# A change to a kernel

A Trainium2 kernel in Tile for eight cores. Each change is traced through the code before it is run; then its result is given, and at the end why.

## The inputs

From the reference program:

~~~python
kernel_name = 'mk_adaln_d1_jaxref_r8_867e32'
_drawn_inputs = setup_float32
def setup_float32(seed: int=0):
    np.random.seed(seed)
    _w = jnp.asarray
    def _L0_attn_setup():
        import jax, jax.numpy as jnp
        import numpy as np
        import math
        D_MODEL = 128
        NUM_HEADS = 16
        D_K = D_MODEL // NUM_HEADS
        B, S = (2, 256)
        def _linear_weight(key, out_f, in_f):
            return jax.random.normal(key, (out_f, in_f), jnp.float32) * math.sqrt(2.0 / in_f)
        key = jax.random.key(0)
        ks = jax.random.split(key, 5)
        x = jax.random.normal(ks[0], (B, S, D_MODEL), jnp.float32)
        return {'x': x, 'Wq': _linear_weight(ks[1], D_MODEL, D_MODEL), 'bq': jnp.zeros((D_MODEL,), jnp.float32), 'Wk': _linear_weight(ks[2], D_MODEL, D_MODEL), 'bk': jnp.zeros((D_MODEL,), jnp.float32), 'Wv': _linear_weight(ks[3], D_MODEL, D_MODEL), 'bv': jnp.zeros((D_MODEL,), jnp.float32), 'Wo': _linear_weight(ks[4], D_MODEL, D_MODEL), 'bo': jnp.zeros((D_MODEL,), jnp.float32)}
    _L0_attn_in = _L0_attn_setup()
    def _L0_ffn_setup():
        import jax, jax.numpy as jnp
        import numpy as np
        B, T, E = (2, 256, 128)
        NEXP, TOPK, INTER = (8, 2, 176)
        key = jax.random.key(0)
        ks = jax.random.split(key, 5)
        s = 0.02
        return {'x': jax.random.normal(ks[0], (B, T, E), dtype=jnp.float32), 'gate_w': jax.random.normal(ks[1], (NEXP, E), dtype=jnp.float32) * s, 'wg': jax.random.normal(ks[2], (NEXP, INTER, E), dtype=jnp.float32) * s, 'wu': jax.random.normal(ks[3], (NEXP, INTER, E), dtype=jnp.float32) * s, 'wd': jax.random.normal(ks[4], (NEXP, E, INTER), dtype=jnp.float32) * s}
    _L0_ffn_in = _L0_ffn_setup()
    _L0_c = _w((lambda *s: np.random.randn(*s).astype(np.float32) * 0.05)(16, 128))
    _L0_wmod = _w((lambda *s: np.random.randn(*s).astype(np.float32) * 0.05)(128, 6 * 128) * 128 ** (-0.5))
    _d = {'L0_attn_x': _L0_attn_in['x'], 'L0_attn_Wq': _L0_attn_in['Wq'], 'L0_attn_bq': _L0_attn_in['bq'], 'L0_attn_Wk': _L0_attn_in['Wk'], 'L0_attn_bk': _L0_attn_in['bk'], 'L0_attn_Wv': _L0_attn_in['Wv'], 'L0_attn_bv': _L0_attn_in['bv'], 'L0_attn_Wo': _L0_attn_in['Wo'], 'L0_attn_bo': _L0_attn_in['bo'], 'L0_ffn_gate_w': _L0_ffn_in['gate_w'], 'L0_ffn_wg': _L0_ffn_in['wg'], 'L0_ffn_wu': _L0_ffn_in['wu'], 'L0_ffn_wd': _L0_ffn_in['wd'], 'L0_c': _L0_c, 'L0_wmod': _L0_wmod}
    _x0 = _d['L0_attn_x']
    _d['L0_attn_x'] = jax.random.normal(jax.random.fold_in(jax.random.key(0), 1), (16, 512, 128), dtype=_x0.dtype)
    del _x0
    return _d
def setup_float32(seed=0):
    import zlib
    import numpy as np
    out = dict(_drawn_inputs(seed))
    spreads = {'L0_attn_bq': (0.0, 0.687),
     'L0_attn_bk': (0.0, 0.8),
     'L0_attn_bv': (0.0, 0.1),
     'L0_attn_bo': (0.0, 0.327)}
    factors = {'L0_ffn_gate_w': 8.0, 'L0_ffn_wg': 8.0, 'L0_ffn_wu': 8.0, 'L0_ffn_wd': 8.0}
    for name, (base, spread) in spreads.items():
        noise = np.random.default_rng([zlib.crc32(name.encode()), seed]).standard_normal(out[name].shape)
        drawn = base * np.exp(spread * noise) if base else spread * noise
        out[name] = jnp.asarray(drawn.astype(out[name].dtype))
    for name, factor in factors.items():
        out[name] = (out[name] * factor).astype(out[name].dtype)
    return out
def setup_inputs():
    return {k: jnp.asarray(v).astype(jnp.bfloat16) for k, v in setup_float32(0).items()}
~~~

## The kernel

This version passes the check below.

~~~python
import concourse.tile as tile
import concourse.bass as bass
from concourse import mybir
from concourse.masks import make_identity
BF = mybir.dt.bfloat16
F32 = mybir.dt.float32
ACTF = mybir.ActivationFunctionType
ALU = mybir.AluOpType
D = 128
NH = 16
DK = 8
NE = 8
INTER = 176
NI = NE * INTER
NCH = NI // 128
EPS = 1e-5
SCALE = 8.0 ** -0.5
NDV = 6
CORES = ("core_a", "core_b", "hbm")
def input_shard_spec():
    return {
        "L0_attn_x": (CORES, None, None),
        "L0_c": (CORES, None),
    }
def kernel(tc, ins, outs):
    nc = tc.nc
    out = outs[0]
    x, c = ins["L0_attn_x"], ins["L0_c"]
    groups = [list(range(8))]
    with (
        tc.sbuf_pool(name="const", bufs=1) as cp,
        tc.sbuf_pool(name="work", bufs=2) as wp,
        tc.sbuf_pool(name="ffn", bufs=3) as fp,
        tc.sbuf_pool(name="probs", bufs=4) as pp,
        tc.psum_pool(name="ps_s", bufs=4) as ps_s,
        tc.psum_pool(name="ps_pv", bufs=1) as ps_pv,
        tc.psum_pool(name="ps_m", bufs=3) as ps_m,
        tc.manual_schedule(),
    ):
        x_sb = cp.tile([128, 2, 4, D], BF, name="x_sb")
        xv = x[:, :, :].rearrange("b (p j) d -> p b j d", p=128)
        cT = cp.tile([128, 2], BF, name="cT")
        wq_sb = cp.tile([128, D], BF, name="wq_sb")
        wk_sb = cp.tile([128, D], BF, name="wk_sb")
        wv_sb = cp.tile([128, D], BF, name="wv_sb")
        wo_sb = cp.tile([128, D], BF, name="wo_sb")
        wmod_sb = cp.tile([128, 6 * D], BF, name="wmod_sb")
        bqk = cp.tile([128, 2], BF, name="bqk")
        bvT = cp.tile([128, 1], BF, name="bvT")
        boT = cp.tile([128, 1], BF, name="boT")
        wg_sb = cp.tile([128, NCH, D], BF, name="wg_sb")
        wu_sb = cp.tile([128, NCH, D], BF, name="wu_sb")
        wd_sb = cp.tile([128, NE, INTER], BF, name="wd_sb")
        gw_sb = cp.tile([NE, D], BF, name="gw_sb")
        nc.sync.dma_start(out=x_sb[:, 0], in_=xv[:, 0])
        nc.scalar.dma_start(out=cT[:], in_=c[:, :].rearrange("b d -> d b"))
        nc.scalar.dma_start(out=wmod_sb[:], in_=ins["L0_wmod"][:, :])
        nc.sync.dma_start(out=wk_sb[:], in_=ins["L0_attn_Wk"][:, :])
        nc.sync.dma_start(out=wq_sb[:], in_=ins["L0_attn_Wq"][:, :])
        nc.sync.dma_start(out=wv_sb[:], in_=ins["L0_attn_Wv"][:, :])
        nc.sync.dma_start(out=bqk[:, 1:2], in_=ins["L0_attn_bk"][:].unsqueeze(1))
        nc.sync.dma_start(out=bqk[:, 0:1], in_=ins["L0_attn_bq"][:].unsqueeze(1))
        nc.sync.dma_start(out=bvT[:], in_=ins["L0_attn_bv"][:].unsqueeze(1))
        nc.sync.dma_start(out=x_sb[:, 1], in_=xv[:, 1])
        nc.sync.dma_start(out=wg_sb[:], in_=ins["L0_ffn_wg"][:, :, :].flatten_outer_dims().rearrange("(p k) d -> p k d", p=128))
        nc.sync.dma_start(out=wu_sb[:], in_=ins["L0_ffn_wu"][:, :, :].flatten_outer_dims().rearrange("(p k) d -> p k d", p=128))
        nc.sync.dma_start(out=wo_sb[:], in_=ins["L0_attn_Wo"][:, :])
        nc.sync.dma_start(out=boT[:], in_=ins["L0_attn_bo"][:].unsqueeze(1))
        nc.sync.dma_start(out=wd_sb[:], in_=ins["L0_ffn_wd"][:, :, :].rearrange("e o i -> o e i"))
        nc.sync.dma_start(out=gw_sb[:], in_=ins["L0_ffn_gate_w"][:, :])
        def psm(shape=(128, 512), dt=F32):
            return ps_m.tile(list(shape), dt, name="m", tag="m")
        wz = cp.tile([128, 512], BF, name="wz")
        nc.vector.memset(wz[:], 0.0)
        tl = cp.tile([128, 1], F32, name="tl")
        nc.scalar.activation(tl[:], wz[:, 0:1], ACTF.Tanh)
        nhalf = cp.tile([128, 8], F32, name="nhalf")
        nc.vector.memset(nhalf[:], -0.5)
        id_f = cp.tile([128, 128], F32, name="id_f")
        make_identity(nc, id_f[:])
        id_b = cp.tile([128, 128], BF, name="id_b")
        nc.gpsimd.tensor_copy(id_b[:], id_f[:])
        hmask = cp.tile([128, NH], F32, name="hmask")
        nc.vector.tensor_reduce(hmask[:], id_f[:].rearrange("p (h d) -> p h d", h=NH), mybir.AxisListType.X, ALU.add)
        Vaug = cp.tile([128, 2, 4, NH, DK + 1], BF, name="Vaug")
        KM = [cp.tile([128, NH, 512], BF, name=f"KM{b}") for b in range(2)]
        QT = cp.tile([128, 2, 512], BF, name="QT")
        KT = cp.tile([128, 2, 512], BF, name="KT")
        warm_ps = ps_pv.tile([128, 512], F32, name="pv", tag="pv")
        def warm(n):
            for _ in range(n):
                nc.tensor.matmul(warm_ps[:], lhsT=wz[:, 0:128], rhs=wz[:], start=True, stop=True, skip_group_check=True)
        warm(6)
        def ln_stats(src4, n, name):
            st = wp.tile([128, n, 6], F32, name=name + "_st")
            mv = wp.tile([128, n, 2], F32, name=name + "_mv")
            rs = wp.tile([128, n], F32, name=name + "_rs")
            for j0 in range(0, n, 2):
                j1 = min(j0 + 2, n)
                for j in range(j0, j1):
                    nc.vector.bn_stats(out=st[:, j], in_=src4[:, j])
                for j in range(j0, j1):
                    nc.vector.bn_aggr(out=mv[:, j], in_=st[:, j])
                nc.vector.tensor_scalar_add(rs[:, j0:j1], mv[:, j0:j1, 1], EPS)
                nc.gpsimd.tensor_tensor(rs[:, j0:j1], rs[:, j0:j1], nhalf[:, j0:j1], ALU.pow)
            return mv, rs
        def ln_apply(src4, n, mv, rs, name, eng):
            z = wp.tile([128, n, D], F32, name=name + "_z")
            for j in range(n):
                eng.tensor_scalar(z[:, j], src4[:, j], mv[:, j, 0:1], rs[:, j:j + 1], ALU.subtract, ALU.mult)
            return z
        mvrs0 = ln_stats(x_sb[:, 0], 4, "ln1")
        c_t = cp.tile([128, 2], F32, name="c_t")
        nc.scalar.activation(c_t[:], cT[:], ACTF.Tanh, scale=0.5)
        wmod_f = cp.tile([128, 6 * D], F32, name="wmod_f")
        nc.scalar.copy(wmod_f[:, 0:256], wmod_sb[:, 0:256])
        silT = cp.tile([128, 2], F32, name="silT")
        nc.vector.scalar_tensor_tensor(silT[:], c_t[:], 1.0, cT[:], ALU.add, ALU.mult)
        nc.vector.tensor_scalar_mul(silT[:], silT[:], 0.5)
        nc.gpsimd.tensor_copy(wmod_f[:, 256:], wmod_sb[:, 256:])
        nc.gpsimd.memset(KM[0][:, NDV:].bitcast(F32), 0.0)
        nc.gpsimd.memset(Vaug[:, :, :, :, DK:DK + 1], 1.0)
        modT = cp.tile([128, 4, 2], F32, name="modT")
        def mod_mm(js):
            ps = psm()
            for k, j in enumerate(js):
                nc.tensor.matmul(ps[:, 2 * k:2 * k + 2], lhsT=wmod_f[:, j * D:(j + 1) * D], rhs=silT[:], start=True, stop=True, skip_group_check=True)
            return ps
        wqkvT = cp.tile([128, 3, D], BF, name="wqkvT")
        ps = psm([128, 3, 128], BF)
        for i, w in ((1, wk_sb), (0, wq_sb), (2, wv_sb)):
            nc.tensor.transpose(ps[:, i], w[:], id_b[:])
        nc.scalar.copy(wqkvT[:], ps[:])
        pm = mod_mm((0, 1))
        warm(1)
        mv0, rs0 = mvrs0
        z0 = wp.tile([128, 4, D], F32, name="ln1_z")
        nb0 = cp.tile([128, 4], F32, name="nb0")
        for j0 in (0, 2):
            nc.vector.scalar_tensor_tensor(nb0[:, j0:j0 + 2], mv0[:, j0:j0 + 2, 0], -1.0, rs0[:, j0:j0 + 2], ALU.mult, ALU.mult)
            nc.vector.tensor_scalar(z0[:, j0], x_sb[:, 0, j0], mv0[:, j0, 0:1], rs0[:, j0:j0 + 1], ALU.subtract, ALU.mult)
            nc.scalar.activation(z0[:, j0 + 1], x_sb[:, 0, j0 + 1], ACTF.Identity, bias=nb0[:, j0 + 1:j0 + 2], scale=rs0[:, j0 + 1:j0 + 2])
        nc.vector.tensor_copy(modT[:, 0], pm[:, 0:2])
        nc.vector.tensor_scalar_add(modT[:, 1], pm[:, 2:4], 1.0)
        def zT_of(z, n):
            ps = psm()
            for j in range(n):
                nc.tensor.transpose(ps[:, j * 128:(j + 1) * 128], z[:, j], id_f[:])
            return ps
        def km(h, c0=0, c1=512):
            nc.vector.tensor_scalar_mul(KM[0][:, h, c0:c1], KT[:, 0, c0:c1], hmask[:, h:h + 1])
        def km_dma(b, h):
            nc.sync.dma_start(out=KM[b][DK * h:DK * h + DK, h], in_=KT[DK * h:DK * h + DK, b])
        def v_proj(b, hT):
            ps = psm()
            for j in range(4):
                nc.tensor.matmul(ps[:, j * 128:(j + 1) * 128], lhsT=hT[:, j * 128:(j + 1) * 128], rhs=wqkvT[:, 2], start=True, stop=True, skip_group_check=True)
            (nc.scalar.copy if b == 0 else nc.vector.tensor_copy)(
                Vaug[:, b, :, :, 0:DK], ps[:].rearrange("p (j h d) -> p j h d", j=4, h=NH))
        def bank():
            return ps_s.tile([128, 512], F32, name="S", tag="S")
        zb = [bank(), bank()]
        for j in range(4):
            nc.tensor.transpose(zb[j // 2][:, (j % 2) * 128:(j % 2) * 128 + 128], z0[:, j], id_f[:])
        hT0 = wp.tile([128, 512], BF, name="hT")
        nc.scalar.activation(hT0[:, 0:256], zb[0][:, 0:256], ACTF.Identity, bias=modT[:, 0, 0:1], scale=modT[:, 1, 0:1])
        nc.vector.tensor_scalar(hT0[:, 256:512], zb[1][:, 0:256], modT[:, 1, 0:1], modT[:, 0, 0:1], ALU.mult, ALU.add)
        pm2 = mod_mm((3, 4, 2, 5))
        kb = [bank(), psm()]
        qb = [bank(), psm()]
        for c in range(2):
            nc.tensor.matmul(kb[c][:, 0:256], lhsT=wqkvT[:, 1], rhs=hT0[:, c * 256:c * 256 + 256], start=True, stop=True, skip_group_check=True)
            nc.tensor.matmul(qb[c][:, 0:256], lhsT=wqkvT[:, 0], rhs=hT0[:, c * 256:c * 256 + 256], start=True, stop=True, skip_group_check=True)
        nc.scalar.activation(KT[:, 0, 0:256], kb[0][:, 0:256], ACTF.Identity, bias=bqk[:, 1:2])
        nc.vector.tensor_scalar_add(QT[:, 0, 0:256], qb[0][:, 0:256], bqk[:, 0:1])
        nc.scalar.activation(KT[:, 0, 256:512], kb[1][:, 0:256], ACTF.Identity, bias=bqk[:, 1:2])
        km(0, 0, 256)
        km(0, 256, 512)
        v_proj(0, hT0)
        for h in range(1, NDV):
            km(h)
        for h in range(NDV, NH):
            km_dma(0, h)
        nc.vector.tensor_scalar_add(QT[:, 0, 256:512], qb[1][:, 0:256], bqk[:, 0:1])
        for c in range(4):
            nc.gpsimd.memset(KM[1][:, 4 * c:4 * c + 4].bitcast(F32), 0.0)
        def place(chunk, u):
            n_kt = 4 // chunk[2]
            per = 4 // n_kt
            return u // per, n_kt * (u % per), n_kt, chunk[2] * 128
        def qk(chunk, u):
            b, j0, nj = chunk
            h, k0, n_kt, W = place(chunk, u)
            S = bank()
            for ki in range(n_kt):
                nc.tensor.matmul(
                    S[:, ki * W:(ki + 1) * W], lhsT=KM[b][:, h, (k0 + ki) * 128:(k0 + ki + 1) * 128],
                    rhs=QT[:, b, j0 * 128:j0 * 128 + W], start=True, stop=True, skip_group_check=True)
            return S
        def exp(S):
            P = pp.tile([128, 512], BF, name="P", tag="P")
            nc.scalar.activation(P[:], S[:], ACTF.Exp, scale=SCALE)
            return P
        def pvmm(chunk, u, P, pv):
            b, j0, nj = chunk
            h, k0, n_kt, W = place(chunk, u)
            for ki in range(n_kt):
                for j in range(nj):
                    nc.tensor.matmul(pv[:, j, h], lhsT=P[:, ki * W + j * 128:ki * W + (j + 1) * 128], rhs=Vaug[:, b, k0 + ki, h],
                                     start=(u == 0 and ki == 0 and j == 0), stop=(k0 + ki == 3), skip_group_check=True)
        def normalise(chunk, pv):
            nj = chunk[2]
            rec = wp.tile([128, nj, NH], F32, name="rec", tag="rec")
            nc.vector.reciprocal(rec[:], pv[:, :, :, DK])
            O = wp.tile([128, nj, D], BF, name="O", tag="O")
            nc.vector.tensor_tensor(O[:].rearrange("p j (h d) -> p j h d", h=NH), pv[:, :, :, 0:DK],
                                    rec[:].unsqueeze(3).to_broadcast([128, nj, NH, DK]), ALU.mult)
            return O
        def qkv1():
            mv, rs = ln_stats(x_sb[:, 1], 4, "ln1")
            yield 2
            z = ln_apply(x_sb[:, 1], 4, mv, rs, "ln1", nc.vector)
            yield 1.5
            ps = psm()
            for j in range(4):
                nc.tensor.transpose(ps[:, j * 128:(j + 1) * 128], z[:, j], id_f[:])
            hT = wp.tile([128, 512], BF, name="hT")
            nc.vector.tensor_scalar(hT[:], ps[:], modT[:, 1, 1:2], modT[:, 0, 1:2], ALU.mult, ALU.add)
            yield 1.5
            for i, dst in ((1, KT), (0, QT)):
                ps = psm()
                nc.tensor.matmul(ps[:], lhsT=wqkvT[:, i], rhs=hT[:], start=True, stop=True)
                nc.vector.tensor_scalar_add(dst[:, 1], ps[:], bqk[:, i:i + 1])
                if i == 1:
                    for h in range(NH):
                        km_dma(1, h)
                yield 1
            v_proj(1, hT)
            yield 1
        W_ = {}
        def weights():
            nc.vector.tensor_copy(modT[:, 2], pm2[:, 0:2])
            nc.vector.tensor_scalar_add(modT[:, 3], pm2[:, 2:4], 1.0)
            graw = cp.tile([128, 4], F32, name="graw")
            nc.vector.tensor_copy(graw[:], pm2[:, 4:8])
            gabs = cp.tile([128, 4], F32, name="gabs")
            nc.vector.scalar_tensor_tensor(gabs[:], graw[:], -1.0, graw[:], ALU.mult, ALU.max)
            nc.vector.tensor_scalar_max(gabs[:], gabs[:], 0.25)
            gsg = cp.tile([128, 4], F32, name="gsg")
            nc.vector.tensor_scalar(gsg[:], graw[:], 0.0, 2.0, ALU.is_ge, ALU.mult)
            gcl = cp.tile([128, 4], F32, name="gcl")
            nc.vector.scalar_tensor_tensor(gcl[:], gsg[:], -1.0, gabs[:], ALU.add, ALU.mult)
            yield 1
            W_["wgT"] = cp.tile([128, NCH, 128], BF, name="wgT")
            W_["wuT"] = cp.tile([128, NCH, 128], BF, name="wuT")
            for nm, src in (("wgT", wg_sb), ("wuT", wu_sb)):
                for k0 in range(0, NCH, 4):
                    n = min(4, NCH - k0)
                    ps = psm([128, 4, 128], BF)
                    for k in range(n):
                        nc.tensor.transpose(ps[:, k], src[:, k0 + k], id_b[:])
                    nc.vector.tensor_copy(W_[nm][:, k0:k0 + n], ps[:, 0:n])
                    yield 0.8
            wos = cp.tile([128, 2, 128], BF, name="wos")
            for b in range(2):
                nc.vector.tensor_scalar_mul(wos[:, b], wo_sb[:], gcl[:, b:b + 1])
            yield 1
            W_["woT"] = woT = cp.tile([128, 2, 128], BF, name="woT")
            ps = psm([128, 2, 128], BF)
            for b in range(2):
                nc.tensor.transpose(ps[:, b], wos[:, b], id_b[:])
            nc.vector.tensor_copy(woT[:], ps[:])
            W_["xr"] = xr = cp.tile([128, 2, 4, D], F32, name="xr")
            yield 1
            ps = psm()
            for b in range(2):
                nc.tensor.matmul(ps[:, b:b + 1], lhsT=woT[:, b], rhs=bvT[:], start=True, stop=True, skip_group_check=True)
            gbo = cp.tile([128, 2], F32, name="gbo")
            nc.vector.scalar_tensor_tensor(gbo[:], gcl[:, 0:2], boT[:, 0:1], ps[:, 0:2], ALU.mult, ALU.add)
            gbx = cp.tile([128, 2, 128], F32, name="gbx")
            for b in range(2):
                nc.gpsimd.tensor_copy(gbx[:, b], gbo[:, b:b + 1].to_broadcast([128, 128]))
            yield 1.5
            ps = psm([128, 2, 128])
            for b in range(2):
                nc.tensor.transpose(ps[:, b], gbx[:, b], id_f[:])
            gbr = cp.tile([128, 2, 128], F32, name="gbr")
            nc.vector.tensor_copy(gbr[:], ps[:])
            for b in range(2):
                nc.gpsimd.tensor_tensor(xr[:, b], x_sb[:, b], gbr[:, b:b + 1].to_broadcast([128, 4, D]), ALU.add)
            yield 1
            ps = psm([128, 8], BF)
            nc.tensor.transpose(ps[:], gw_sb[:], id_b[0:8, 0:8])
            W_["gwT"] = cp.tile([128, NE], F32, name="gwT")
            nc.vector.tensor_copy(W_["gwT"][:], ps[:])
            W_["wdT"] = cp.tile([128, 2, NCH, 128], BF, name="wdT")
            W_["gcl"] = gcl
            yield from down_weights(0)
        def down_weights(b):
            wds = cp.tile([128, NI], BF, name=f"wds{b}")
            nc.vector.tensor_scalar_mul(wds[:], wd_sb[:].rearrange("p e i -> p (e i)"), W_["gcl"][:, 2 + b:3 + b])
            wdv = wds[:].rearrange("p (q k) -> p k q", k=NCH)
            yield 1.2
            for k0 in range(0, NCH, 4):
                n = min(4, NCH - k0)
                ps = psm([128, 4, 128], BF)
                for k in range(n):
                    nc.tensor.transpose(ps[:, k], wdv[:, k0 + k], id_b[:])
                nc.vector.tensor_copy(W_["wdT"][:, b, k0:k0 + n], ps[:, 0:n])
                yield 0.8
        ov = out[:, :, :].rearrange("(r b) (p j) d -> b p r j d", b=2, j=4)
        def gather(b, j0, nj, yout):
            every = cp.tile([128, 8, nj * D], BF, name=f"every{b}{j0}")
            with tc.collective(replica_groups=groups, shared_outs=[every[:]], sems=1) as cc:
                (recv,) = cc.sems
                inc = cc.remote_dma_broadcast_einops(every[:], yout[:].rearrange("p j d -> p (j d)"), remote_sem=recv, repeat="R p f -> S p R f")
                cc.wait_inc(recv, inc, acquire=[every[:]])
            nc.sync.dma_start(out=ov[b][:, :, j0:j0 + nj], in_=every[:].rearrange("p r (j d) -> p r j d", j=nj))
        def ffn(chunk, O, last):
            b, j0, nj = chunk
            T = nj * 128
            ps = psm([128, T], BF)
            for j in range(nj):
                nc.tensor.transpose(ps[:, j * 128:(j + 1) * 128], O[:, j], id_b[:])
            OT = wp.tile([128, T], BF, name="OT", tag="OT")
            nc.vector.tensor_copy(OT[:], ps[:])
            yield 1
            x2 = wp.tile([128, nj, D], F32, name="x2", tag="x2")
            ps = psm()
            for j in range(nj):
                nc.tensor.matmul(ps[:, j * 128:(j + 1) * 128], lhsT=OT[:, j * 128:(j + 1) * 128], rhs=W_["woT"][:, b], start=True, stop=True, skip_group_check=True)
            nc.vector.tensor_tensor(x2[:], ps[:, 0:T].rearrange("p (j d) -> p j d", j=nj), W_["xr"][:, b, j0:j0 + nj], ALU.add)
            mv, rs = ln_stats(x2, nj, "ln2")
            yield 2
            z = ln_apply(x2, nj, mv, rs, "ln2", nc.vector)
            yield 1
            ps = zT_of(z, nj)
            h2f = wp.tile([128, T], F32, name="h2f", tag="h2f")
            nc.vector.tensor_scalar(h2f[:], ps[:, 0:T], modT[:, 3, b:b + 1], modT[:, 2, b:b + 1], ALU.mult, ALU.add)
            h2b = wp.tile([128, T], BF, name="h2b", tag="h2b")
            if last:
                nc.scalar.activation(h2b[:], ps[:, 0:T], ACTF.Identity, bias=modT[:, 2, b:b + 1], scale=modT[:, 3, b:b + 1])
            else:
                nc.gpsimd.tensor_copy(h2b[:], h2f[:])
            yield 1.5
            ps = psm()
            for j in range(nj):
                nc.tensor.matmul(ps[:, j * 8:(j + 1) * 8], lhsT=h2f[:, j * 128:(j + 1) * 128], rhs=W_["gwT"][:], start=True, stop=True, skip_group_check=True)
            sc = wp.tile([128, nj, 8], F32, name="sc", tag="sc")
            nc.vector.tensor_copy(sc[:], ps[:, 0:nj * 8].rearrange("p (j e) -> p j e", j=nj))
            top = wp.tile([128, nj, 8], F32, name="top", tag="top")
            for j in range(nj):
                nc.vector.max(out=top[:, j], in_=sc[:, j])
            dm = wp.tile([128, nj], F32, name="dm", tag="dm")
            nc.vector.tensor_tensor(dm[:], top[:, :, 0], top[:, :, 1], ALU.subtract)
            yield 1
            KP = 256 // T
            HT = fp.tile([128, NCH, T], BF, name="HT", tag=f"HT{nj}", bufs=2)
            Gb = wp.tile([128, T], BF, name="Gb", tag="Gb")
            live = []
            def gu(k):
                n = min(KP, NCH - k)
                pgu = psm([128, 2, KP, T])
                for i in range(n):
                    nc.tensor.matmul(pgu[:, 0, i], lhsT=W_["wgT"][:, k + i], rhs=h2b[:], start=True, stop=True, skip_group_check=True)
                for i in range(n):
                    nc.tensor.matmul(pgu[:, 1, i], lhsT=W_["wuT"][:, k + i], rhs=h2b[:], start=True, stop=True, skip_group_check=True)
                live.append((k, n, pgu))
            def act():
                k, n, pgu = live.pop(0)
                tg = fp.tile([128, KP, T], F32, name="tg", tag="tg")
                nc.scalar.activation(tg[:, 0:n], pgu[:, 0, 0:n], ACTF.Tanh, scale=0.5)
                sg = fp.tile([128, KP, T], F32, name="sg", tag="sg")
                nc.vector.scalar_tensor_tensor(sg[:, 0:n], tg[:, 0:n], 1.0, pgu[:, 0, 0:n], ALU.add, ALU.mult)
                Hr = fp.tile([128, KP, T], BF, name="Hr", tag="Hr", bufs=4)
                nc.vector.tensor_tensor(Hr[:, 0:n], pgu[:, 1, 0:n], sg[:, 0:n], ALU.mult)
                return k, n, Hr
            def gated(k, n, Hr):
                (nc.vector if last else nc.gpsimd).tensor_tensor(
                    HT[:, k:k + n], Hr[:, 0:n], Gb[:].unsqueeze(1).to_broadcast([128, n, T]), ALU.mult)
            gu(0)
            th = wp.tile([128, nj], F32, name="thg", tag="thg")
            nc.scalar.activation(th[:], dm[:], ACTF.Tanh, scale=0.5)
            pr = wp.tile([128, nj, 2], F32, name="pr", tag="pr")
            nc.vector.tensor_scalar(pr[:, :, 0], th[:], 0.25, 0.25, ALU.mult, ALU.add)
            nc.vector.tensor_scalar(pr[:, :, 1], th[:], -0.25, 0.25, ALU.mult, ALU.add)
            gate = wp.tile([128, nj, 8], F32, name="gate", tag="gate")
            g2 = wp.tile([128, nj, 8], F32, name="g2", tag="g2")
            for j in range(nj):
                nc.vector.tensor_scalar(gate[:, j], sc[:, j], top[:, j, 0:1], pr[:, j, 0:1], ALU.is_equal, ALU.mult)
                nc.vector.tensor_scalar(g2[:, j], sc[:, j], top[:, j, 1:2], pr[:, j, 1:2], ALU.is_equal, ALU.mult)
            gx = wp.tile([128, nj, 8, 16], BF, name="gx", tag="gx")
            for j in range(nj):
                nc.vector.tensor_tensor(gx[:, j], gate[:, j].unsqueeze(2).to_broadcast([128, 8, 16]), g2[:, j].unsqueeze(2).to_broadcast([128, 8, 16]), ALU.add)
            yield 1
            gu(KP)
            r0 = act()
            yield 1
            ps = psm([128, T], BF)
            for j in range(nj):
                nc.tensor.transpose(ps[:, j * 128:(j + 1) * 128], gx[:, j].rearrange("p e i -> p (e i)"), id_b[:])
            nc.vector.tensor_copy(Gb[:], ps[:])
            gated(*r0)
            for k in range(2 * KP, NCH, KP):
                gu(k)
                gated(*act())
                yield 0.75
            gated(*act())
            yield 0.2 if last else 2
            yps = psm([128, nj, 128])
            for j in range(nj):
                for k in range(NCH):
                    nc.tensor.matmul(yps[:, j], lhsT=HT[:, k, j * 128:(j + 1) * 128], rhs=W_["wdT"][:, b, k], start=(k == 0), stop=(k == NCH - 1), skip_group_check=True)
            yout = cp.tile([128, nj, D], BF, name=f"y{b}{j0}")
            nc.vector.tensor_tensor(yout[:], yps[:], x2[:], ALU.add)
            yield 1
            gather(b, j0, nj, yout)
            yield 0
        chunks = [(0, 0, 2), (0, 2, 2), (1, 0, 2), (1, 2, 1), (1, 3, 1)]
        units = []
        for n, ch in enumerate(chunks):
            nu = 16 * ch[2]
            units += [(n, u, nu) for u in range(nu)]
        streams = []
        def start(gen, credit=0.0):
            streams.append([gen, credit])
        def pump(budget):
            for st in list(streams):
                st[1] += budget
                while st[1] > 0:
                    try:
                        st[1] -= next(st[0])
                    except StopIteration:
                        streams.remove(st)
                        break
        pvs = {}
        prev = None
        start(weights(), -2.0)
        start(qkv1(), -3.0)
        def do_pv(item):
            n, u, nu, P = item
            ch = chunks[n]
            if u == 0:
                pvs[n] = ps_pv.tile([128, ch[2], NH, DK + 1], F32, name="pv", tag="pv")
            pvmm(ch, u, P, pvs[n])
            if u == nu - 1:
                O = normalise(ch, pvs[n])
                start(ffn(ch, O, n == len(chunks) - 1), -0.9 if n < len(chunks) - 1 else 0.0)
        LOOK = 3
        Ss = [qk(chunks[n], u) for n, u, _ in units[:LOOK]]
        for g, (n, u, nu) in enumerate(units):
            if n == 1 and u == 12:
                start(down_weights(1))
            if g + LOOK < len(units):
                n2, u2, _ = units[g + LOOK]
                Ss.append(qk(chunks[n2], u2))
            P = exp(Ss.pop(0))
            if prev is not None:
                do_pv(prev)
            prev = (n, u, nu, P)
            pump(0.5 if nu == 32 else 0.65)
        do_pv(prev)
        while streams:
            pump(0.5)
~~~

## The check

Each version is built for the chip and then run in the instruction-level simulator with its race detector on. The run must end, and the outputs must be finite and agree with the reference within bounds. A version can fail by a data race, a semaphore race, a deadlock, NaN or inf, wrong values, a read of memory that it has not written, or a refusal by the build. The simulator fills memory that was never written with NaN and refuses most reads of bytes that still belong to an earlier tile. Tile gives a tile its slot at its first write; tiles of one tag take their slots in the order in which the code first writes them, while other ready work may be reordered; a deadlock over slots is found when the kernel is built.

## Change 1, to the kernel above

~~~diff
--- before.py
+++ after.py
@@ -3,6 +3,8 @@
 from concourse import mybir
 from concourse.masks import make_identity
 BF = mybir.dt.bfloat16
+I32 = mybir.dt.int32
+U8 = mybir.dt.uint8
 F32 = mybir.dt.float32
 ACTF = mybir.ActivationFunctionType
 ALU = mybir.AluOpType
@@ -15,6 +17,7 @@
 NCH = NI // 128
 EPS = 1e-5
 SCALE = 8.0 ** -0.5
+SMAX = 76.0
 NDV = 6
 CORES = ("core_a", "core_b", "hbm")
 def input_shard_spec():
@@ -74,6 +77,8 @@
         nc.vector.memset(wz[:], 0.0)
         tl = cp.tile([128, 1], F32, name="tl")
         nc.scalar.activation(tl[:], wz[:, 0:1], ACTF.Tanh)
+        one_f = cp.tile([128, 1], F32, name="one_f")
+        nc.vector.memset(one_f[:], 1.0)
         nhalf = cp.tile([128, 8], F32, name="nhalf")
         nc.vector.memset(nhalf[:], -0.5)
         id_f = cp.tile([128, 128], F32, name="id_f")
@@ -132,7 +137,6 @@
             nc.tensor.transpose(ps[:, i], w[:], id_b[:])
         nc.scalar.copy(wqkvT[:], ps[:])
         pm = mod_mm((0, 1))
-        warm(1)
         mv0, rs0 = mvrs0
         z0 = wp.tile([128, 4, D], F32, name="ln1_z")
         nb0 = cp.tile([128, 4], F32, name="nb0")
@@ -165,7 +169,6 @@
         hT0 = wp.tile([128, 512], BF, name="hT")
         nc.scalar.activation(hT0[:, 0:256], zb[0][:, 0:256], ACTF.Identity, bias=modT[:, 0, 0:1], scale=modT[:, 1, 0:1])
         nc.vector.tensor_scalar(hT0[:, 256:512], zb[1][:, 0:256], modT[:, 1, 0:1], modT[:, 0, 0:1], ALU.mult, ALU.add)
-        pm2 = mod_mm((3, 4, 2, 5))
         kb = [bank(), psm()]
         qb = [bank(), psm()]
         for c in range(2):
@@ -234,15 +237,29 @@
                 if i == 1:
                     for h in range(NH):
                         km_dma(1, h)
+                    sk = square(KT, 1)
+                else:
+                    sq = square(QT, 1)
                 yield 1
             v_proj(1, hT)
+            yield 0.75
+            norms(sk, 0, 1)
+            yield 0.75
+            norms(sq, 1, 1)
+            yield 1
+            yield from verdict()
+            checked.append(True)
             yield 1
         W_ = {}
         def weights():
+            pm2 = mod_mm((3, 4))
+            yield 1
             nc.vector.tensor_copy(modT[:, 2], pm2[:, 0:2])
             nc.vector.tensor_scalar_add(modT[:, 3], pm2[:, 2:4], 1.0)
+            pm2 = mod_mm((2, 5))
+            yield 1
             graw = cp.tile([128, 4], F32, name="graw")
-            nc.vector.tensor_copy(graw[:], pm2[:, 4:8])
+            nc.vector.tensor_copy(graw[:], pm2[:, 0:4])
             gabs = cp.tile([128, 4], F32, name="gabs")
             nc.vector.scalar_tensor_tensor(gabs[:], graw[:], -1.0, graw[:], ALU.mult, ALU.max)
             nc.vector.tensor_scalar_max(gabs[:], gabs[:], 0.25)
@@ -308,6 +325,69 @@
                     nc.tensor.transpose(ps[:, k], wdv[:, k0 + k], id_b[:])
                 nc.vector.tensor_copy(W_["wdT"][:, b, k0:k0 + n], ps[:, 0:n])
                 yield 0.8
+        gmax = cp.tile([NH, 2, 2], F32, name="gmax")
+        flag = cp.tile([1, 1], I32, name="flag")
+        safe_OT = cp.tile([128, 2, 512], BF, name="safe_OT")
+        safe_m = cp.tile([128, 256], U8, name="safe_m")
+        nc.gpsimd.memset(safe_OT[:], 0.0)
+        nc.gpsimd.memset(safe_m[:], 0)
+        hmb = cp.tile([128, NH], BF, name="hmb")
+        nc.vector.tensor_copy(hmb[:], hmask[:])
+        def square(t, b):
+            sq = wp.tile([128, 512], BF, name="sq", tag="sq")
+            nc.gpsimd.tensor_tensor(sq[:], t[:, b], t[:, b], ALU.mult)
+            return sq
+        def norms(sq, i, b):
+            ps = psm()
+            nc.tensor.matmul(ps[0:NH, :], lhsT=hmb[:], rhs=sq[:], start=True, stop=True, skip_group_check=True)
+            nc.vector.tensor_reduce(gmax[:, i, b:b + 1], ps[0:NH, :], mybir.AxisListType.X, ALU.max)
+        def bounds0():
+            sk = square(KT, 0)
+            sq = square(QT, 0)
+            yield 5
+            norms(sk, 0, 0)
+            yield 1
+            norms(sq, 1, 0)
+            yield 1
+        def verdict():
+            over = cp.tile([NH, 2], F32, name="over")
+            nc.vector.tensor_tensor(over[:], gmax[:, 0], gmax[:, 1], ALU.mult)
+            nc.vector.tensor_scalar(over[:], over[:], (SMAX / SCALE) ** 2, None, ALU.is_le)
+            yield 0.8
+            ps = psm()
+            nc.tensor.matmul(ps[0:1, 0:2], lhsT=one_f[0:NH, 0:1], rhs=over[:], start=True, stop=True, skip_group_check=True)
+            cnt = cp.tile([1, 1], F32, name="cnt")
+            nc.vector.tensor_reduce(cnt[:], ps[0:1, 0:2], mybir.AxisListType.X, ALU.add)
+            nc.vector.tensor_scalar(flag[:], cnt[:], 2.0 * NH - 0.5, None, ALU.is_lt)
+            yield 1
+        def shifted():
+            nc.vector.memset(safe_m[:], 1)
+            for b in range(2):
+                for j in range(4):
+                    acc = psm([128, NH, DK + 1])
+                    for h in range(NH):
+                        sp = psm()
+                        nc.tensor.matmul(sp[:], lhsT=QT[:, b, j * 128:(j + 1) * 128], rhs=KM[b][:, h], start=True, stop=True, skip_group_check=True)
+                        nm = wp.tile([128, 1], F32, name="nm", tag="nm")
+                        nc.vector.tensor_reduce(nm[:], sp[:], mybir.AxisListType.X, ALU.max)
+                        nc.vector.tensor_scalar_mul(nm[:], nm[:], -SCALE)
+                        Pq = wp.tile([128, 512], BF, name="Pq", tag="Pq")
+                        nc.scalar.activation(Pq[:], sp[:], ACTF.Exp, bias=nm[:], scale=SCALE)
+                        tp = psm([128, 4, 128], BF)
+                        for k in range(4):
+                            nc.tensor.transpose(tp[:, k], Pq[:, k * 128:(k + 1) * 128], id_b[:])
+                        PT = wp.tile([128, 4, 128], BF, name="PT", tag="PT")
+                        nc.vector.tensor_copy(PT[:], tp[:])
+                        for k in range(4):
+                            nc.tensor.matmul(acc[:, h], lhsT=PT[:, k], rhs=Vaug[:, b, k, h], start=(h == 0 and k == 0), stop=(k == 3), skip_group_check=True)
+                    rec = wp.tile([128, NH], F32, name="srec", tag="srec")
+                    nc.vector.reciprocal(rec[:], acc[:, :, DK])
+                    O = wp.tile([128, D], BF, name="sO", tag="sO")
+                    nc.vector.tensor_tensor(O[:].rearrange("p (h d) -> p h d", h=NH), acc[:, :, 0:DK],
+                                            rec[:].unsqueeze(2).to_broadcast([128, NH, DK]), ALU.mult)
+                    tp = psm([128, 128], BF)
+                    nc.tensor.transpose(tp[:], O[:], id_b[:])
+                    nc.vector.tensor_copy(safe_OT[:, b, j * 128:(j + 1) * 128], tp[:])
         ov = out[:, :, :].rearrange("(r b) (p j) d -> b p r j d", b=2, j=4)
         def gather(b, j0, nj, yout):
             every = cp.tile([128, 8, nj * D], BF, name=f"every{b}{j0}")
@@ -319,41 +399,33 @@
         def ffn(chunk, O, last):
             b, j0, nj = chunk
             T = nj * 128
+            def cost(v):
+                return 0.75 if last else v
             ps = psm([128, T], BF)
             for j in range(nj):
                 nc.tensor.transpose(ps[:, j * 128:(j + 1) * 128], O[:, j], id_b[:])
             OT = wp.tile([128, T], BF, name="OT", tag="OT")
             nc.vector.tensor_copy(OT[:], ps[:])
-            yield 1
+            nc.vector.copy_predicated(OT[:], safe_m[:, 0:T], safe_OT[:, b, j0 * 128:j0 * 128 + T])
+            yield cost(1)
             x2 = wp.tile([128, nj, D], F32, name="x2", tag="x2")
             ps = psm()
             for j in range(nj):
                 nc.tensor.matmul(ps[:, j * 128:(j + 1) * 128], lhsT=OT[:, j * 128:(j + 1) * 128], rhs=W_["woT"][:, b], start=True, stop=True, skip_group_check=True)
             nc.vector.tensor_tensor(x2[:], ps[:, 0:T].rearrange("p (j d) -> p j d", j=nj), W_["xr"][:, b, j0:j0 + nj], ALU.add)
             mv, rs = ln_stats(x2, nj, "ln2")
-            yield 2
+            yield cost(2)
             z = ln_apply(x2, nj, mv, rs, "ln2", nc.vector)
-            yield 1
+            yield cost(1)
             ps = zT_of(z, nj)
             h2f = wp.tile([128, T], F32, name="h2f", tag="h2f")
-            nc.vector.tensor_scalar(h2f[:], ps[:, 0:T], modT[:, 3, b:b + 1], modT[:, 2, b:b + 1], ALU.mult, ALU.add)
             h2b = wp.tile([128, T], BF, name="h2b", tag="h2b")
             if last:
                 nc.scalar.activation(h2b[:], ps[:, 0:T], ACTF.Identity, bias=modT[:, 2, b:b + 1], scale=modT[:, 3, b:b + 1])
-            else:
+            nc.vector.tensor_scalar(h2f[:], ps[:, 0:T], modT[:, 3, b:b + 1], modT[:, 2, b:b + 1], ALU.mult, ALU.add)
+            if not last:
                 nc.gpsimd.tensor_copy(h2b[:], h2f[:])
-            yield 1.5
-            ps = psm()
-            for j in range(nj):
-                nc.tensor.matmul(ps[:, j * 8:(j + 1) * 8], lhsT=h2f[:, j * 128:(j + 1) * 128], rhs=W_["gwT"][:], start=True, stop=True, skip_group_check=True)
-            sc = wp.tile([128, nj, 8], F32, name="sc", tag="sc")
-            nc.vector.tensor_copy(sc[:], ps[:, 0:nj * 8].rearrange("p (j e) -> p j e", j=nj))
-            top = wp.tile([128, nj, 8], F32, name="top", tag="top")
-            for j in range(nj):
-                nc.vector.max(out=top[:, j], in_=sc[:, j])
-            dm = wp.tile([128, nj], F32, name="dm", tag="dm")
-            nc.vector.tensor_tensor(dm[:], top[:, :, 0], top[:, :, 1], ALU.subtract)
-            yield 1
+            yield cost(1.5)
             KP = 256 // T
             HT = fp.tile([128, NCH, T], BF, name="HT", tag=f"HT{nj}", bufs=2)
             Gb = wp.tile([128, T], BF, name="Gb", tag="Gb")
@@ -370,15 +442,36 @@
                 k, n, pgu = live.pop(0)
                 tg = fp.tile([128, KP, T], F32, name="tg", tag="tg")
                 nc.scalar.activation(tg[:, 0:n], pgu[:, 0, 0:n], ACTF.Tanh, scale=0.5)
-                sg = fp.tile([128, KP, T], F32, name="sg", tag="sg")
-                nc.vector.scalar_tensor_tensor(sg[:, 0:n], tg[:, 0:n], 1.0, pgu[:, 0, 0:n], ALU.add, ALU.mult)
-                Hr = fp.tile([128, KP, T], BF, name="Hr", tag="Hr", bufs=4)
-                nc.vector.tensor_tensor(Hr[:, 0:n], pgu[:, 1, 0:n], sg[:, 0:n], ALU.mult)
+                Hr = fp.tile([128, KP, T], BF, name="Hr", tag="Hr", bufs=6)
+                if drained:
+                    ub = fp.tile([128, KP, T], BF, name="ub", tag="ub")
+                    nc.scalar.copy(ub[:, 0:n], pgu[:, 1, 0:n])
+                    sg = fp.tile([128, KP, T], BF, name="sgb", tag="sgb")
+                    nc.vector.scalar_tensor_tensor(sg[:, 0:n], tg[:, 0:n], 1.0, pgu[:, 0, 0:n], ALU.add, ALU.mult)
+                    nc.vector.tensor_tensor(Hr[:, 0:n], ub[:, 0:n], sg[:, 0:n], ALU.mult)
+                else:
+                    sg = fp.tile([128, KP, T], F32, name="sg", tag="sg")
+                    nc.vector.scalar_tensor_tensor(sg[:, 0:n], tg[:, 0:n], 1.0, pgu[:, 0, 0:n], ALU.add, ALU.mult)
+                    nc.vector.tensor_tensor(Hr[:, 0:n], pgu[:, 1, 0:n], sg[:, 0:n], ALU.mult)
                 return k, n, Hr
             def gated(k, n, Hr):
-                (nc.vector if last else nc.gpsimd).tensor_tensor(
+                (nc.vector if last and k + n == NCH else nc.gpsimd).tensor_tensor(
                     HT[:, k:k + n], Hr[:, 0:n], Gb[:].unsqueeze(1).to_broadcast([128, n, T]), ALU.mult)
+            ps = psm()
+            for j in range(nj):
+                nc.tensor.matmul(ps[:, j * 8:(j + 1) * 8], lhsT=h2f[:, j * 128:(j + 1) * 128], rhs=W_["gwT"][:], start=True, stop=True, skip_group_check=True)
+            sc = wp.tile([128, nj, 8], F32, name="sc", tag="sc")
+            nc.vector.tensor_copy(sc[:], ps[:, 0:nj * 8].rearrange("p (j e) -> p j e", j=nj))
+            top = wp.tile([128, nj, 8], F32, name="top", tag="top")
+            for j in range(nj):
+                nc.vector.max(out=top[:, j], in_=sc[:, j])
+            dm = wp.tile([128, nj], F32, name="dm", tag="dm")
+            nc.vector.tensor_tensor(dm[:], top[:, :, 0], top[:, :, 1], ALU.subtract)
             gu(0)
+            yield cost(1)
+            gu(KP)
+            ready = [act()]
+            yield 0.75
             th = wp.tile([128, nj], F32, name="thg", tag="thg")
             nc.scalar.activation(th[:], dm[:], ACTF.Tanh, scale=0.5)
             pr = wp.tile([128, nj, 2], F32, name="pr", tag="pr")
@@ -392,16 +485,19 @@
             gx = wp.tile([128, nj, 8, 16], BF, name="gx", tag="gx")
             for j in range(nj):
                 nc.vector.tensor_tensor(gx[:, j], gate[:, j].unsqueeze(2).to_broadcast([128, 8, 16]), g2[:, j].unsqueeze(2).to_broadcast([128, 8, 16]), ALU.add)
-            yield 1
-            gu(KP)
-            r0 = act()
-            yield 1
+            gu(2 * KP)
+            ready.append(act())
+            yield 0.75
+            gu(3 * KP)
+            ready.append(act())
+            yield 0.75
             ps = psm([128, T], BF)
             for j in range(nj):
                 nc.tensor.transpose(ps[:, j * 128:(j + 1) * 128], gx[:, j].rearrange("p e i -> p (e i)"), id_b[:])
             nc.vector.tensor_copy(Gb[:], ps[:])
-            gated(*r0)
-            for k in range(2 * KP, NCH, KP):
+            for r in ready:
+                gated(*r)
+            for k in range(4 * KP, NCH, KP):
                 gu(k)
                 gated(*act())
                 yield 0.75
@@ -411,6 +507,8 @@
             for j in range(nj):
                 for k in range(NCH):
                     nc.tensor.matmul(yps[:, j], lhsT=HT[:, k, j * 128:(j + 1) * 128], rhs=W_["wdT"][:, b, k], start=(k == 0), stop=(k == NCH - 1), skip_group_check=True)
+                if j < nj - 1:
+                    yield 0.75
             yout = cp.tile([128, nj, D], BF, name=f"y{b}{j0}")
             nc.vector.tensor_tensor(yout[:], yps[:], x2[:], ALU.add)
             yield 1
@@ -422,6 +520,8 @@
             nu = 16 * ch[2]
             units += [(n, u, nu) for u in range(nu)]
         streams = []
+        checked = []
+        drained = []
         def start(gen, credit=0.0):
             streams.append([gen, credit])
         def pump(budget):
@@ -436,7 +536,7 @@
         pvs = {}
         prev = None
         start(weights(), -2.0)
-        start(qkv1(), -3.0)
+        start(qkv1(), -2.0)
         def do_pv(item):
             n, u, nu, P = item
             ch = chunks[n]
@@ -447,10 +547,18 @@
                 O = normalise(ch, pvs[n])
                 start(ffn(ch, O, n == len(chunks) - 1), -0.9 if n < len(chunks) - 1 else 0.0)
         LOOK = 3
+        checked_at = 0
+        GENG = (mybir.EngineType.PE, mybir.EngineType.Activation, mybir.EngineType.DVE)
         Ss = [qk(chunks[n], u) for n, u, _ in units[:LOOK]]
         for g, (n, u, nu) in enumerate(units):
-            if n == 1 and u == 12:
+            if n == 0 and u == 8:
+                start(bounds0())
+            if n == 1 and u == 20:
                 start(down_weights(1))
+            if len(checked) == 1 and g == checked_at + 2:
+                unsafe = nc.values_load(flag[0:1, 0:1], engines=GENG, min_val=0, max_val=1)
+                with tc.If(unsafe != 0):
+                    shifted()
             if g + LOOK < len(units):
                 n2, u2, _ = units[g + LOOK]
                 Ss.append(qk(chunks[n2], u2))
@@ -458,7 +566,11 @@
             if prev is not None:
                 do_pv(prev)
             prev = (n, u, nu, P)
-            pump(0.5 if nu == 32 else 0.65)
+            if not checked:
+                checked_at = g
+            pump(0.5 if nu == 32 else 0.6)
+        drained.append(True)
+        assert checked_at + 2 < 33
         do_pv(prev)
         while streams:
             pump(0.5)
~~~

### Trace

1. The hunks, in order.
- New constants: I32, U8, SMAX, and `one_f`, a [128,1] fp32 tile.
- `warm(1)` and the early `pm2` go. `mod_mm` is now called twice inside `weights()` on tag "m".
- `qkv1` gains squares, norms and a verdict. New tiles are `gmax`, `flag`, `safe_OT`, `safe_m`, `hmb`, `over`, `cnt` and tag "sq" (bufs 2).
- `shifted()` is a fallback under `tc.If`, using psm, "Pq", "PT", "nm", "srec" and "sO".
- `ffn` gains `copy_predicated`, an earlier gate/up start, Hr bufs 6, a `drained` branch with "ub" and "sgb", and a yield inside the yps loop.
- The driver: `bounds0` at unit 8, `down_weights(1)` at unit 20 of chunk 1, a flag load with the If, and an assert.

2. Does splitting `pm2` lose a column? `mod_mm((3, 4))` writes columns 0:4. Reads are 0:2 into `modT[:, 2]` and 2:4 into `modT[:, 3]`. `mod_mm((2, 5))` writes 0:4 and `graw` reads 0:4, so gate 2 is at 0:2 and gate 5 at 2:4. This matches the old 4:8, and `gcl[:, 2 + b]` keeps its meaning. `warm_ps` has no reader, so removing one warm loses no data.

3. When do the streams run? `qkv1` has 0.5(g+1)-2 credits at unit g. The K step has 5 before it and runs at g=14; Q (6) at 16; `v_proj` (7) at 18; `norms(sk, 0, 1)` (7.75) at 19; `norms(sq, 1, 1)` (8.5) at 21; the verdict (9.5) at 23; `checked` (11.3) at 26. `bounds0` starts at g=8 with both squares; its norms run at 18 and 20. All four `gmax` entries are therefore written before `over` reads them. `checked_at` is 26, the If comes at g=28, and `28 < 33` holds.

4. Tag "sq" has two slots and four tiles. At g=8 tiles 1 and 2 take both. Tile 3 is written at g=14, yet tile 1 is last read by the PE at g=18. Can this close a cycle? GpSimd stops at the third square until the PE's matmul of unit 18. Before that matmul the PE has scores, PV, weight transposes and the b=1 projections. None needs GpSimd work issued after the third square: the `gbx` copies come when `weights` passes 9.8 credits, at g=23, and the `pow` of `qkv1` was at g=4.
The PE order is norms of tile 1 (g=18), tile 3 (19), tile 2 (20), tile 4 (21). Tile 3 waits on the release at 18, tile 4 on the release at 19, and each consumer lies after the release its producer needs. The order is acyclic, provided that waiting GpSimd work does not stop other engines' ready work, which is the stated slot behaviour.

5. Tag "m" has three slots. Which tiles cross a yield? Outside `ffn`, `pm2` does, early, with everything else transient. At g=28 `weights` has 12.5 credits and has passed its `gwT` step; no m tile is held. No `ffn` is running, since chunk 0's starts in `do_pv` at g=32. So `shifted()` begins with three free slots: `acc` holds one, `sp` and `tp` alternate over two, each consumed before its next reuse. Three S tiles of the four-slot ps_s pool are in flight, already given slots, and `shifted()` takes none there.

6. Can the ffn streams need a fourth m slot? For nj=2, KP=1: `gu(0)`, then at each step `gu` makes two live and `act` leaves one. At the Gb transpose one pgu plus `ps` is two. The loop k=4..10 peaks at two and ends with one, which the last `act` pops. `yps` is held over one new yield. Two streams give 1+2=3 at most. For nj=1, KP=2: gu at 0, 2, 4, 6, 8, 10, with n=1 at the end.
Can three streams be open? An nj=2 ffn costs 17.75. Chunk 2's starts at g=96 with -0.9 and gets 32×0.6=19.2, that is 18.3 by g=127, so it is finished before chunk 4's starts. Chunk 1's, started at g=64, is done by about g=101, before chunk 3's at 112. Two at most.

7. Do the two-slot and six-slot SBUF tags hold? With at most two ffn streams, x2, h2b and Gb need two. Hr: three in `ready` per stream, so six at the worst, and bufs=6. HT1 has two, for chunks 3 and 4. The "sg" and "sgb" tags are separate, with three slots each and immediate consumption.

8. Who writes `safe_OT` and `safe_m` before the first `copy_predicated`? `nc.gpsimd.memset(safe_OT[:], 0.0)` and `memset(safe_m[:], 0)` run in the setup text, ahead of any ffn. Shapes: mask [128,T] with T≤256, data `safe_OT[:, b, j0*128 : j0*128+T]`, at most 512. With the mask zero OT is unchanged.

9. Is the flag zero for these inputs? The threshold is (76·√8)² ≈ 46,200 on max|q|²·max|k|². After layer norm and Wq with variance 2/128, a q element has variance about 2.5; eight give a mean near 20 and a maximum of perhaps 70. The product is several thousand, so `over` is 1 in all 32 cells. The fp32 sum is 32, and `is_lt` 31.5 gives 0; the body is skipped. bf16 rounding of the squares cannot bridge that factor.

10. Are the operands legal? `norms` writes a 16-row by 512-column fp32 bank, and VectorE reduces it along the free axis. The Trainium skill's PSUM page bars GpSimd from PSUM: the squares read SBUF QT and KT, and `gated` reads Hr and Gb. `ub` leaves PSUM by ScalarE, sg and Hr each read one PSUM operand, and that page allows VectorE only one. The body of `shifted` uses only PE, ACT and DVE, the engines in `GENG`. Its accumulation starts only at h=0, k=0, so other heads find clear bits and overwrite.

11. Are late reads fed? `down_weights(1)` starts at g=52 and costs 3.6; chunk 2's yps comes after g=120. W_["wdT"] is made at g=28, before it. The last chunk's `gated` writes disjoint HT slices from GpSimd and VectorE, and the yps matmuls read all of HT as tracked tile accesses. SBUF growth is roughly 13 KiB over a total well under the limit.

12. Forecast: no fault was followed to an end. The riskiest new access is the third "sq" square, issued while both slots are occupied; it closes because `norms(sk, 0, 0)` on the PE needs no later GpSimd result. After it comes the conditional block under manual scheduling, whose builder behaviour is not printed. A pass is expected, with a deadlock the leading alternative.

Verdict before the run: it passes the check (chance of passing: 77 in 100).

### Result

The version passed the check.

## Why change 1 passed

A near version read memory that it had not written, or went out of bounds:

~~~text
concourse.bass_interp.WorkerFailure: Worker process crashed during simulation: 1 (exit code 1), 2 (exit code 1), 3 (exit code 1), 4 (exit code 1), 5 (exit code 1), 6 (exit code 1), 7 (exit code 1), 8 (exit code 1)
Worker 1 raised RuntimeError: Attempt to read data for sbuf tensor flag_270 (id: 44) accessed memory that's uninitialized
(The other workers' errors are in this exception's `raised`, and on stderr.)
~~~

From that version to this one:

~~~diff
--- before.py
+++ after.py
@@ -238,9 +238,17 @@
                     for h in range(NH):
                         km_dma(1, h)
+                    sk = square(KT, 1)
+                else:
+                    sq = square(QT, 1)
                 yield 1
             v_proj(1, hT)
-            yield 1
-            yield from bounds(1)
+            yield 0.75
+            norms(sk, 0, 1)
+            yield 0.75
+            norms(sq, 1, 1)
+            yield 1
             yield from verdict()
+            checked.append(True)
+            yield 1
         W_ = {}
         def weights():
@@ -326,13 +334,20 @@
         hmb = cp.tile([128, NH], BF, name="hmb")
         nc.vector.tensor_copy(hmb[:], hmask[:])
-        def bounds(b):
-            for i, t in enumerate((KT, QT)):
-                sq = wp.tile([128, 512], BF, name="sq", tag="sq")
-                nc.gpsimd.tensor_tensor(sq[:], t[:, b], t[:, b], ALU.mult)
-                yield 2.5
-                ps = psm()
-                nc.tensor.matmul(ps[0:NH, :], lhsT=hmb[:], rhs=sq[:], start=True, stop=True, skip_group_check=True)
-                nc.vector.tensor_reduce(gmax[:, i, b:b + 1], ps[0:NH, :], mybir.AxisListType.X, ALU.max)
-                yield 1
+        def square(t, b):
+            sq = wp.tile([128, 512], BF, name="sq", tag="sq")
+            nc.gpsimd.tensor_tensor(sq[:], t[:, b], t[:, b], ALU.mult)
+            return sq
+        def norms(sq, i, b):
+            ps = psm()
+            nc.tensor.matmul(ps[0:NH, :], lhsT=hmb[:], rhs=sq[:], start=True, stop=True, skip_group_check=True)
+            nc.vector.tensor_reduce(gmax[:, i, b:b + 1], ps[0:NH, :], mybir.AxisListType.X, ALU.max)
+        def bounds0():
+            sk = square(KT, 0)
+            sq = square(QT, 0)
+            yield 5
+            norms(sk, 0, 0)
+            yield 1
+            norms(sq, 1, 0)
+            yield 1
         def verdict():
             over = cp.tile([NH, 2], F32, name="over")
@@ -506,4 +521,5 @@
             units += [(n, u, nu) for u in range(nu)]
         streams = []
+        checked = []
         drained = []
         def start(gen, credit=0.0):
@@ -521,5 +537,5 @@
         prev = None
         start(weights(), -2.0)
-        start(qkv1(), -3.0)
+        start(qkv1(), -2.0)
         def do_pv(item):
             n, u, nu, P = item
@@ -530,15 +546,15 @@
             if u == nu - 1:
                 O = normalise(ch, pvs[n])
-                start(ffn(ch, O, n == len(chunks) - 1), (-0.9 if n else -3.0) if n < len(chunks) - 1 else 0.0)
+                start(ffn(ch, O, n == len(chunks) - 1), -0.9 if n < len(chunks) - 1 else 0.0)
         LOOK = 3
-        GU = 4
+        checked_at = 0
         GENG = (mybir.EngineType.PE, mybir.EngineType.Activation, mybir.EngineType.DVE)
         Ss = [qk(chunks[n], u) for n, u, _ in units[:LOOK]]
         for g, (n, u, nu) in enumerate(units):
             if n == 0 and u == 8:
-                start(bounds(0))
+                start(bounds0())
             if n == 1 and u == 20:
                 start(down_weights(1))
-            if n == 1 and u == GU:
+            if len(checked) == 1 and g == checked_at + 2:
                 unsafe = nc.values_load(flag[0:1, 0:1], engines=GENG, min_val=0, max_val=1)
                 with tc.If(unsafe != 0):
@@ -551,6 +567,9 @@
                 do_pv(prev)
             prev = (n, u, nu, P)
+            if not checked:
+                checked_at = g
             pump(0.5 if nu == 32 else 0.6)
         drained.append(True)
+        assert checked_at + 2 < 33
         do_pv(prev)
         while streams:
~~~

The easiest place to break is the load of `flag`. `nc.values_load(flag[0:1, 0:1], ...)` is traced by the Python loop, while the instruction that writes `flag` is traced only when `pump` has resumed `verdict()` far enough. If the load is traced first, no earlier write of `flag` exists for Tile to order it behind, and the load reads unwritten SBUF.

The near version loaded at a fixed unit, `if n == 1 and u == GU:` with `GU = 4`, so at g=36. Its verdict came late: `qkv1` started at -3.0 and then ran `yield from bounds(1)`, which cost two rounds of 2.5 plus 1. By its credits the `flag` write fell around g=37, after the load. The message fits: `flag_270` "accessed memory that's uninitialized".

The passing version ties the load to the write. `checked.append(True)` follows `yield from verdict()`; `checked_at = g` stops advancing once that has run; the load needs `len(checked) == 1 and g == checked_at + 2`. Here the write is traced at g=24, `checked` is filled at g=26, and the load follows at g=28. `assert checked_at + 2 < 33` keeps the fallback ahead of the first `ffn`, started at g=32. That a load must be traced after its write comes from the code and the message.

On a chip. No chip run of this version is shown, and a pass in the simulator leaves that open.

The trace in hindsight. The forecast was right. Step 3 decided it: it placed the verdict at g=23 and `checked` at g=26, before a load conditioned on `checked`. The write of `flag` follows the verdict's first yield, at g=24. Step 12 named the third "sq" square as riskiest; the near version broke at the flag load instead.

Step 5, "At g=28 `weights` has 12.5 credits and has passed its `gwT` step", is false where the If is traced: the pump of g=28 comes after the If, so `weights` has 12.0 credits there, and `gwT` follows 12.3. It comes later in the same unit. No m tile is held either way.

Step 10, "sg and Hr each read one PSUM operand", holds only until `drained` is set: in the drained branch Hr reads `ub` and `sg`, both in SBUF, which keeps the rule as well.

Step 12 left the conditional under manual scheduling open; the pass settles that it builds and that the untaken branch does no harm in the simulator. The body of `shifted()` was not shown executing.

To carry over. When a loop that resumes generators also reads a tile one of them writes, count the credits to see that the write is traced before the read, and look for a line that ties the read to the write and not to a fixed unit.
